# A change to a kernel

A Trainium2 kernel in Tile. Each change is traced through the code before it is run; then its result is given, and at the end why.

## The inputs

From the reference program:

~~~python
kernel_name = 'mk_macaron_d1_jaxref_r8_ae60fc'
_drawn_inputs = setup_inputs
def setup_inputs(seed: int=0):
    np.random.seed(seed)
    _w = jnp.asarray
    def _L0_attn_setup():
        import jax, jax.numpy as jnp
        import numpy as np
        DIM = 128
        DIM_HEAD = 16
        HEADS = 8
        EPS = 1e-05
        def rms_norm(x, gamma):
            n = jnp.sqrt(jnp.sum(x * x, axis=-1, keepdims=True))
            return gamma * (x / jnp.maximum(n, 1e-12)) * x.shape[-1] ** 0.5
        def second_taylor_expansion(x):
            d = x.shape[-1]
            x0 = jnp.ones(x.shape[:-1] + (1,), dtype=x.dtype)
            x2 = jnp.einsum('...i,...j->...ij', x, x) * 0.5 ** 0.5
            x2 = x2.reshape(x.shape[:-1] + (d * d,))
            return jnp.concatenate([x0, x, x2], axis=-1)
        key = jax.random.key(seed)
        ks = jax.random.split(key, 4)
        b, n = (4, 1024)
        dim_inner = DIM_HEAD * HEADS
        x = jax.random.normal(ks[0], (b, n, DIM), dtype=jnp.float32)
        gamma = jnp.ones((DIM,), dtype=jnp.float32)
        w_q = jax.random.normal(ks[1], (DIM, dim_inner), dtype=jnp.float32) * DIM ** (-0.5)
        w_kv = jax.random.normal(ks[2], (DIM, dim_inner * 2), dtype=jnp.float32) * DIM ** (-0.5)
        w_out = jax.random.normal(ks[3], (dim_inner, DIM), dtype=jnp.float32) * dim_inner ** (-0.5)
        return {'x': x, 'gamma': gamma, 'w_q': w_q, 'w_kv': w_kv, 'w_out': w_out}
    _L0_attn_in = _L0_attn_setup()
    def _L0_ffn_setup():
        import jax, jax.numpy as jnp
        import numpy as np
        D, H, O, E, TOPK = (128, 512, 128, 8, 2)
        B, L = (2, 256)
        ROUTE_SCALE = 1.0
        key = jax.random.key(seed)
        ks = jax.random.split(key, 7)
        gb = float(np.sqrt(6.0 / (E + D)))
        return {'x': jax.random.normal(ks[0], (B, L, D), dtype=jnp.float32), 'gate_w': jax.random.uniform(ks[1], (E, D), jnp.float32, -gb, gb), 'gate_b': jnp.zeros((E,), jnp.float32), 'w1': jax.random.normal(ks[2], (E, D, H), jnp.float32) * 0.02, 'b1': jnp.zeros((E, H), jnp.float32), 'w2': jax.random.normal(ks[3], (E, H, O), jnp.float32) * 0.02, 'b2': jnp.zeros((E, O), jnp.float32)}
    _L0_ffn_in = _L0_ffn_setup()
    _d = {'L0_attn_x': _L0_attn_in['x'], 'L0_attn_gamma': _L0_attn_in['gamma'], 'L0_attn_w_q': _L0_attn_in['w_q'], 'L0_attn_w_kv': _L0_attn_in['w_kv'], 'L0_attn_w_out': _L0_attn_in['w_out'], 'L0_ffn_gate_w': _L0_ffn_in['gate_w'], 'L0_ffn_gate_b': _L0_ffn_in['gate_b'], 'L0_ffn_w1': _L0_ffn_in['w1'], 'L0_ffn_b1': _L0_ffn_in['b1'], 'L0_ffn_w2': _L0_ffn_in['w2'], 'L0_ffn_b2': _L0_ffn_in['b2']}
    _x0 = _d['L0_attn_x']
    _d['L0_attn_x'] = jax.random.normal(jax.random.fold_in(jax.random.key(seed), 1), (8, 512, 128), dtype=_x0.dtype)
    del _x0
    return _d
def setup_inputs(seed=0):
    import zlib
    import numpy as np
    out = dict(_drawn_inputs(seed))
    spreads = {'L0_attn_gamma': (1.0, 0.2),
     'L0_ffn_gate_b': (0.0, 0.8),
     'L0_ffn_b1': (0.0, 0.49),
     'L0_ffn_b2': (0.0, 0.1)}
    factors = {}
    for name, (base, spread) in spreads.items():
        noise = np.random.default_rng([zlib.crc32(name.encode()), seed]).standard_normal(out[name].shape)
        drawn = base * np.exp(spread * noise) if base else spread * noise
        out[name] = jnp.asarray(drawn.astype(out[name].dtype))
    for name, factor in factors.items():
        out[name] = (out[name] * factor).astype(out[name].dtype)
    return out
~~~

## The kernel

This version passes the check below. Parts that the changes do not touch are left out, as marked.

~~~python
from contextlib import ExitStack
from itertools import chain
import concourse.bass as bass
import concourse.tile as tile
from concourse import mybir
from concourse.masks import make_identity
from concourse._compat import with_exitstack
F32 = mybir.dt.float32
I32 = mybir.dt.int32
AF = mybir.ActivationFunctionType
ALU = mybir.AluOpType
AX = mybir.AxisListType
PSUM = bass.MemoryType.PSUM
P = 128
# ... lines 15 to 18 left out
E = 8
LN_EPS = 1e-5
NORM_MIN = 1e-12
# ... lines 22 to 28 stand in the diff
    nc = tc.nc
    B, S, D = x.shape
# ... lines 31 to 47 stand in the diff
        return ps_mis.tile([P, S], F32, tag="mis", name=name)
    def row(t, b):
        return t[b].rearrange("(p t) d -> p t d", t=T)
    x_all = const.tile([P, B * T, D], F32, name="x_all")
    xs = [x_all[:, bass.ts(b, T), :] for b in range(B)]
    gwT = const.tile([P, E], F32, name="gwT")
    gb = const.tile([P, 1, E], F32, name="gb")
    b1s = const.tile([P, E, NC], F32, name="b1s")
# ... lines 56 to 72 left out
    ident = const.tile([P, P], F32, name="ident")
    make_identity(nc, ident)
    all_ones = const.tile([P, P], F32, name="all_ones")
    nc.gpsimd.memset(all_ones, 1.0)
    below = const.tile([P, P], F32, name="below")
    nc.gpsimd.affine_select(out=below, in_=all_ones, compare_op=ALU.is_gt, fill=0.0, base=0, pattern=[[1, P]], channel_multiplier=-1)
# ... lines 79 to 151 stand in the diff
    ones = const.tile([P, 1], F32, name="ones")
    nc.gpsimd.memset(ones, 1.0)
    vs = [const.tile([P, T, HEADS, SLOT], F32, name=f"v{i}") for i in range(3)]
# ... lines 155 to 159 left out
    wq = const.tile([P, 2, NS, 2, DH], F32, name="wq")
    wk = const.tile([P, HEADS * DH], F32, name="wk")
    wv = const.tile([P, HEADS * DH], F32, name="wv")
# ... lines 163 to 169 stand in the diff
        raw_q = wq_raw.rearrange("p (s k d) -> p s k d", s=NS, k=2)
        raw_v = wkv_raw[:, nk : 2 * nk].rearrange("p (s k d) -> p s k d", s=NS, k=2)
        for k in range(2):
            nc.vector.tensor_scalar(wq[:, k, :, k, :], raw_q[:, :, k, :], gam_q, None, ALU.mult)
# ... lines 174 to 183 stand in the diff
        seed = small.tile([P, C], I32, tag="rs_seed", name=f"rs_{name}")
        nc.vector.tensor_scalar(seed, half, -1.0, RSQRT_SEED, ALU.mult, ALU.add)
        y = seed.bitcast(F32)
        for i in range(3):
            t = small.tile([P, C], F32, tag="rs_t", name=f"rt_{name}_{i}")
            nc.vector.scalar_tensor_tensor(t, y, -0.5, y, ALU.mult, ALU.mult)
# ... lines 190 to 194 left out
    def normed(xt, C, rms, name):
# ... lines 196 to 206 left out
        if rms:
# ... lines 208 to 211 left out
            yield
            rn = rsqrt(n2, C, f"{name}r")
            both = small.tile([P, C], F32, tag="both", name=f"rb_{name}")
            nc.vector.tensor_tensor(both, r, rn, ALU.mult)
            r = both
# ... lines 217 to 232 stand in the diff
    class Route:
        def __init__(self, b, n, second):
# ... lines 235 to 241 stand in the diff
            xn = yield from normed(x_all[:, cols, :], C, False, name)
            xnT = []
            for i in range(n):
                xnT.append(transposed(xn, i, name))
                yield
# ... lines 247 to 252 left out
            def new(tag, shape=(P, C, E)):
                return small.tile(list(shape), F32, tag=tag, name=f"{tag}_{name}")
# ... lines 255 to 267 left out
            pr = new("pr")
            nc.vector.tensor_tensor(pr, ex, bc(rs), ALU.mult)
            chose, gate = choices[s][:, :, cols], gates[s][:, :, cols]
            def first_max(p, k):
                w = chose[:, k]
                nc.vector.tensor_reduce(gate[:, k], p, AX.X, ALU.max)
                nc.vector.tensor_tensor(w, p, bc(gate[:, k]), ALU.is_equal)
                nc.vector.tensor_tensor(w, w, order.to_broadcast([P, C, E]), ALU.mult)
# ... lines 276 to 289 stand in the diff
            nc.vector.tensor_tensor(took.rearrange("p e t -> p t e"), one, two, ALU.add)
            upto = new("upto", (P, E, C))
            nc.vector.tensor_tensor_scan(
                upto.rearrange("p e t -> p (e t)"), runs[n], took.rearrange("p e t -> p (e t)"), 0.0, ALU.mult, ALU.add
# ... lines 294 to 304 left out
            both = new("sel", (P, 2, C, E))
            nc.vector.tensor_tensor(both, chose, place.unsqueeze(1).to_broadcast([P, 2, C, E]), ALU.mult)
            nc.vector.tensor_reduce(at[s][:, :, cols], both, AX.X, ALU.add)
            nc.vector.tensor_copy(rows[s][:, :, cols], at[s][:, :, cols])
            yield
# ... lines 310 to 328 stand in the diff
                crep[:, 0 : E * NC].rearrange("p (e c) -> p e c", c=NC), count.unsqueeze(2).to_broadcast([P, E, NC])
            )
            pc = psum_misc(f"pc_{name}")
            nc.tensor.matmul(pc[:, 0:E], lhsT=all_ones, rhs=count, start=True, stop=True)
            c8 = small.tile([P, E], F32, tag="c8", name=f"c8_{name}")
            nc.vector.tensor_copy(c8, pc[:, 0:E])
            ends = prep.tile([1, E], I32, tag="ends", name=f"ends_{name}")
            nc.vector.tensor_tensor(ends, c8[0:1], region[0:1, 0, :], ALU.add)
            pn = psum_misc(f"pn_{name}")
            nc.tensor.matmul(pn[0:Q, 0:1], lhsT=crep, rhs=ones, start=True, stop=True)
            ni = small.tile([Q, 1], I32, tag="ni", name=f"ni_{name}")
            nc.vector.tensor_scalar(ni, pn[0:Q, 0:1], float(N - 1), None, ALU.add)
# ... lines 341 to 350 stand in the diff
            lo = small.tile([Q, 1], F32, tag="lo", name=f"lo_{name}")
            nc.vector.tensor_copy(lo, px[0:Q, 0:1])
# ... lines 353 to 362 stand in the diff
            nc.vector.tensor_tensor(ev[:, 1:2], ev[:, 1:2], which[:, 2:3], ALU.mult)
            yield
            pe = psum_misc(f"pe_{name}")
# ... lines 366 to 380 stand in the diff
            t8 = small.tile([P, E], F32, tag="t8", name=f"t8_{name}")
            nc.vector.tensor_copy(t8, n8)
            upto = small.tile([P, E], F32, tag="upto", name=f"upto_{name}")
            nc.vector.tensor_tensor_scan(upto, t8, t8, 0.0, ALU.add, ALU.bypass)
            nc.vector.tensor_tensor(upto, upto, t8, ALU.subtract)
# ... lines 386 to 408 stand in the diff
        def turn(self, j):
# ... lines 410 to 431 stand in the diff
            py = ps_acc.tile([P, N], F32, tag="acc", name=f"py_{name}")
            for c in range(NC):
                nc.tensor.matmul(py, lhsT=self.w[j][1][:, c, :], rhs=self.h[j][c], start=(c == 0), stop=(c == NC - 1))
            self.yT[j] = work.tile([P, N], F32, tag="yT", name=f"yT_{name}", bufs=3)
            nc.scalar.activation(self.yT[j], py, AF.Identity, bias=self.bias[:, NC, j : j + 1])
        def back(self, j):
            name = f"{self.name}_{j}"
            pb = psum_misc(f"py_{name}")
            for u in range(N // P):
# ... lines 441 to 467 stand in the diff
        def prep(self):
            name = self.name
            xnT = transposed(self.xn, self.at, name)
            yield
            self.q = []
            for k in range(3):
                w = wk if k == 2 else wq[:, k].rearrange("p s k d -> p (s k d)")
                pq = psum_misc(f"pq_{name}_{k}")
                nc.tensor.matmul(pq, lhsT=w, rhs=xnT, start=True, stop=True)
                t = prep.tile([P, S], F32, tag=f"q{k}", name=f"q{k}_{name}")
                nc.scalar.copy(t, pq)
                self.q.append(t)
                if k == 1:
                    yield
            yield
            self.v = vs[self.b % 3]
            pv = psum_misc(f"pv_{name}")
            for t in range(T):
                nc.tensor.matmul(pv[:, bass.ts(t, P)], lhsT=xnT[:, bass.ts(t, P)], rhs=wv, start=True, stop=True)
            nc.vector.tensor_copy(
                self.v.rearrange("p t h s -> p (t h) s")[:, :, 0:DH], pv.rearrange("p (n d) -> p n d", d=DH)
            )
            xsum = small.tile([P, 1], F32, tag="xsum", name=f"xsum_{name}")
            nc.vector.tensor_reduce(xsum, xnT, AX.X, ALU.add)
            pc = psum_misc(f"pc_{name}")
            for k in range(2):
                nc.tensor.matmul(pc[:, k : k + 1], lhsT=wvs[:, k].rearrange("p s d -> p (s d)"), rhs=xsum, start=True, stop=True)
            self.sums = small.tile([P, 2], F32, tag="sums", name=f"sums_{name}")
            nc.vector.tensor_scalar(self.sums, pc[:, 0:2], count, None, ALU.add)
# ... lines 497 to 509 stand in the diff
            ws = []
            for j in range(2):
                w = work.tile([P, 2, S], F32, tag="w", name=f"w_{name}_{j}", bufs=6)
                if j == 1 and t == T - 1:
                    s1 = work.tile([P, 2, S], F32, tag="s1", name=f"s1_{name}")
                    nc.vector.tensor_scalar(s1, pss[j], 1.0, None, ALU.add)
                    nc.vector.tensor_tensor(w, s1, s1, ALU.mult)
                else:
                    nc.scalar.activation(w, pss[j], AF.Square, bias=ones)
# ... lines 519 to 524 stand in the diff
                    nc.tensor.matmul(
                        self.av[k][bass.ts(j, SLOT), :], lhsT=self.v[:, t, 2 * j + k, :], rhs=ws[j // 2][:, j % 2], start=(t == 0), stop=(t == T - 1)
                    )
                if t == T - 1:
                    return lambda: self.divided(k)
            self.late.append(values)
        def run_late(self):
            self.late = [n for f in self.late if (n := f())]
        def divided(self, k):
# ... lines 534 to 539 stand in the diff
            pd = pd.rearrange("p (t s d) -> p t s d", t=T, s=NS)
            d = small.tile([P, T, NS], F32, tag="d", name=f"d_{name}")
            nc.vector.tensor_scalar(d, pd[:, :, :, DH], 2.0 * DEN_MIN, None, ALU.max)
            nc.vector.reciprocal(d, d)
            nc.vector.tensor_tensor(
                self.o.rearrange("p t (s k) d -> p t s k d", k=2)[:, :, :, k, :],
                pd[:, :, :, 0:DH],
                d.unsqueeze(3).to_broadcast([P, T, NS, DH]),
# ... lines 548 to 557 stand in the diff
            oT = work.tile([P, S], F32, tag="oT", name=f"oT_{self.name}")
            nc.scalar.copy(oT, pt)
            yield
            po = psum_misc(f"po_{self.name}")
            for t in range(T):
                nc.tensor.matmul(po[:, bass.ts(t, P)], lhsT=oT[:, bass.ts(t, P)], rhs=wo, start=True, stop=True)
# ... lines 564 to 575 stand in the diff
        for t in range(T):
# ... lines 577 to 662 stand in the diff
        if before_it is not None:
            tc.add_manual_dep(
                i, before_it, mybir.DependencyInfo(mybir.DependencyClass.NoSync, mybir.DependencyReason.DATA), reason="order of the source"
            )
        last[i.engine] = i.name
# ... lines 668 to 681 left out
):
# ... lines 683 to 701 left out
    for name, a in ins.items():
        a = np.ascontiguousarray(a)
        arrays[f"in_{name}_dram"] = a
        args.append(nc.dram_tensor(f"in_{name}_dram", a.shape, mybir.dt.from_np(a.dtype), kind="ExternalInput").ap())
    args.append(nc.dram_tensor("out_0_dram", arrays["in_x_dram"].shape, F32, kind="ExternalOutput").ap())
# ... lines 707 to 710 left out
~~~

## The check

Each version is built for the chip and then run in the instruction-level simulator with its race detector on. The run must end, and the outputs must be finite and agree with the reference within bounds. A version can fail by a data race, a semaphore race, a deadlock, NaN or inf, wrong values, a read of memory that it has not written, or a refusal by the build. The simulator fills memory that was never written with NaN and refuses most reads of bytes that still belong to an earlier tile. Tile gives a tile its slot at its first write; tiles of one tag take their slots in the order in which the code first writes them, while other ready work may be reordered; a deadlock over slots is found when the kernel is built.

## Change 1, to the kernel above

~~~diff
--- before.py
+++ after.py
@@ -22,7 +22,7 @@
 DEN_MIN = 1e-5
 RSQRT_SEED = float(0x5F3759DF)
 N = 256
-GROUPS = 2
+GROUPS = ((2, 6), (4, 4))
 STEPS = 8
 @with_exitstack
 def macaron_kernel(ctx: ExitStack, tc: tile.TileContext, x, gamma, w_q, w_kv, w_out, gate_wT, gate_b, w1, b1T, w2, b2, out):
@@ -31,17 +31,19 @@
     H = w1.shape[2]
     T = S // P
     NC = H // P
-    GB = B // GROUPS
-    GT = GB * T
-    NT = (2 * GB * S + E * (N - 1)) // N
-    CAP = GB * S + N
+    big = max(max(g) for g in GROUPS)
+    CAP = big * S + N
+    def tiles_of(rows):
+        return (2 * rows * S + E * (N - 1)) // N
+    NTM = tiles_of(big)
     Q = E * NC + 1
     ROWS = E * CAP + N
+    WIDE = (D, D + 2)
+    TRASH = 2 * B * S
     const = ctx.enter_context(tc.tile_pool(name="const", bufs=1))
     prep = ctx.enter_context(tc.tile_pool(name="prep", bufs=2))
     work = ctx.enter_context(tc.tile_pool(name="work", bufs=2))
     small = ctx.enter_context(tc.tile_pool(name="small", bufs=3))
-    ps_big = ctx.enter_context(tc.tile_pool(name="ps_big", bufs=2, space=PSUM))
     ps_acc = ctx.enter_context(tc.tile_pool(name="ps_acc", bufs=2, space=PSUM))
     ps_mis = ctx.enter_context(tc.tile_pool(name="ps_mis", bufs=2, space=PSUM))
     def psum_misc(name):
@@ -79,73 +81,89 @@
     region = const.tile([P, 1, E], F32, name="region")
     for e in range(E):
         nc.gpsimd.memset(region[:, :, e : e + 1], float(e * CAP))
-    iota_n = const.tile([P, NT], F32, name="iota_n")
-    iota_i = const.tile([P, NT], I32, name="iota_i")
-    nc.gpsimd.iota(iota_i, pattern=[[1, NT]], base=0, channel_multiplier=0)
-    nc.vector.tensor_copy(iota_n, iota_i)
+    iota_n = const.tile([P, NTM], F32, name="iota_n")
+    iota_i = const.tile([P, NTM], I32, name="iota_i")
     before = const.tile([Q, Q], F32, name="before")
     qi = const.tile([Q, 3], I32, name="qi")
     qf = const.tile([Q, 3], F32, name="qf")
+    lead = const.tile([Q, 1], F32, name="lead")
+    qe = const.tile([Q, Q], I32, name="qe")
+    chunk_of = const.tile([Q, NC, NTM], F32, name="chunk_of")
+    last = const.tile([Q, 1], F32, name="last")
+    spare = const.tile([Q, 1], F32, name="spare")
+    which = const.tile([Q, 3], F32, name="which")
+    steps = const.tile([1, NTM], F32, name="steps")
+    eighth = const.tile([Q, P], F32, name="eighth")
+    b1T32 = const.tile([Q, P], F32, name="b1T32")
+    nc.gpsimd.iota(iota_i, pattern=[[1, NTM]], base=0, channel_multiplier=0)
     nc.gpsimd.iota(qi[:, 0:1], pattern=[[0, 1]], base=0, channel_multiplier=1)
-    nc.vector.tensor_scalar(qi[:, 1:2], qi[:, 0:1], NC.bit_length() - 1, None, ALU.arith_shift_right)
-    nc.vector.tensor_scalar(qi[:, 2:3], qi[:, 0:1], NC - 1, None, ALU.bitwise_and)
-    nc.vector.tensor_copy(qf, qi)
-    lead = const.tile([Q, 1], F32, name="lead")
-    nc.vector.tensor_scalar(lead, qf[:, 2:3], 0.0, None, ALU.is_equal)
-    qe = const.tile([Q, Q], I32, name="qe")
     nc.gpsimd.iota(qe, pattern=[[1, Q]], base=0, channel_multiplier=0)
-    nc.vector.tensor_scalar(qe, qe, NC.bit_length() - 1, None, ALU.arith_shift_right)
-    nc.vector.tensor_copy(before, qe)
-    nc.vector.tensor_scalar(before, before, qf[:, 1:2], lead, ALU.is_gt, ALU.mult)
-    chunk_of = const.tile([Q, NC, NT], F32, name="chunk_of")
-    for c in range(NC):
-        nc.vector.tensor_scalar(chunk_of[:, c, :], iota_n[0:Q], 0.0, float(c), ALU.mult, ALU.add)
-    nc.vector.tensor_scalar(chunk_of, chunk_of, qf[:, 2:3], None, ALU.is_equal)
-    last = const.tile([Q, 1], F32, name="last")
-    nc.vector.tensor_scalar(last, qf[:, 1:2], float(E), None, ALU.is_equal)
-    spare = const.tile([Q, 1], F32, name="spare")
-    nc.vector.tensor_scalar(spare, last, 4.0 * NT, None, ALU.mult)
-    which = const.tile([Q, 3], F32, name="which")
-    nc.vector.tensor_scalar(which[:, 0:1], qf[:, 1:2], lead, None, ALU.mult)
-    nc.vector.scalar_tensor_tensor(which[:, 0:1], last, -float(E), which[:, 0:1], ALU.mult, ALU.add)
-    nc.vector.tensor_scalar(which[:, 1:2], qf[:, 1:2], float(CAP), None, ALU.mult)
-    nc.vector.tensor_copy(which[:, 2:3], lead)
-    steps = const.tile([1, 2 * NT], F32, name="steps")
-    nc.vector.memset(steps, 0.0)
-    nc.vector.tensor_scalar(steps[:, NT : 2 * NT], iota_n[0:1], float(N), None, ALU.mult)
-    b1T32 = const.tile([Q, P], F32, name="b1T32")
+    def plan_constants():
+        nc.vector.tensor_copy(twice, twice_i)
+        nc.vector.tensor_reduce(count, count4, AX.X, ALU.add)
+        pb1 = psum_misc("pb1")
+        nc.tensor.transpose(pb1[0 : E * NC, 0:P], b1s.rearrange("p e c -> p (e c)"), ident)
+        nc.vector.memset(b1T32, 0.0)
+        nc.vector.tensor_copy(b1T32[0 : E * NC, :], pb1[0 : E * NC, 0:P])
+        nc.vector.tensor_copy(iota_n, iota_i)
+        nc.vector.tensor_scalar(qi[:, 1:2], qi[:, 0:1], NC.bit_length() - 1, None, ALU.arith_shift_right)
+        nc.vector.tensor_scalar(qi[:, 2:3], qi[:, 0:1], NC - 1, None, ALU.bitwise_and)
+        nc.vector.tensor_copy(qf, qi)
+        nc.vector.tensor_scalar(lead, qf[:, 2:3], 0.0, None, ALU.is_equal)
+        nc.vector.tensor_scalar(qe, qe, NC.bit_length() - 1, None, ALU.arith_shift_right)
+        nc.vector.tensor_copy(before, qe)
+        nc.vector.tensor_scalar(before, before, qf[:, 1:2], lead, ALU.is_gt, ALU.mult)
+        for c in range(NC):
+            nc.vector.tensor_scalar(chunk_of[:, c, :], iota_n[0:Q], 0.0, float(c), ALU.mult, ALU.add)
+        nc.vector.tensor_scalar(chunk_of, chunk_of, qf[:, 2:3], None, ALU.is_equal)
+        nc.vector.tensor_scalar(last, qf[:, 1:2], float(E), None, ALU.is_equal)
+        nc.vector.tensor_scalar(spare, last, 4.0 * NTM, None, ALU.mult)
+        nc.vector.tensor_scalar(which[:, 0:1], qf[:, 1:2], lead, None, ALU.mult)
+        nc.vector.scalar_tensor_tensor(which[:, 0:1], last, -float(E), which[:, 0:1], ALU.mult, ALU.add)
+        nc.vector.tensor_scalar(which[:, 1:2], qf[:, 1:2], float(CAP), None, ALU.mult)
+        nc.vector.tensor_copy(which[:, 2:3], lead)
+        nc.vector.tensor_scalar(eighth, all_ones[0:Q], float(E), qf[:, 1:2], ALU.mult, ALU.subtract)
+        nc.vector.tensor_scalar(eighth, eighth, lead, None, ALU.mult)
+        nc.vector.tensor_scalar(steps, iota_n[0:1], float(N), None, ALU.mult)
     alone = set()
     def apart(key, i):
         tc.declare_no_dep(i.ins, group=key, reason="rows of their own")
         tc.add_to_no_dep_group(key, i.ins)
         alone.add(i.ins.name)
     dram = ctx.enter_context(tc.tile_pool(name="dram", bufs=1, space=bass.MemoryType.DRAM))
-    xg = [[dram.tile([ROWS, D], F32, name=f"xg{i}_{g}") for g in range(GROUPS)] for i in range(2)]
-    yg = [[dram.tile([NT * N, D], F32, name=f"yg{i}_{g}") for g in range(GROUPS)] for i in range(2)]
-    choices = [const.tile([P, 2, B * T, E], F32, name=f"choices{i}") for i in range(2)]
+    xg = [[dram.tile([ROWS, WIDE[i]], F32, name=f"xg{i}_{g}") for g in range(len(GROUPS[i]))] for i in range(2)]
+    yg = [dram.tile([tiles_of(n) * N, D], F32, name=f"yg{g}") for g, n in enumerate(GROUPS[0])]
+    yt = [dram.tile([TRASH + 2, D], F32, name=f"yt{g}") for g in range(len(GROUPS[1]))]
+    choices = [const.tile([P, 2, B * T, E], F32, name="choices")] * 2
     at = [const.tile([P, 2, B * T], F32, name=f"at{i}") for i in range(2)]
     rows = [const.tile([P, 2, B * T], I32, name=f"rows{i}") for i in range(2)]
-    yrows = [const.tile([P, 2, B * T], I32, name=f"yrows{i}") for i in range(2)]
+    yrows = const.tile([P, 2, B * T], I32, name="yrows")
     gates = [const.tile([P, 2, B * T], F32, name=f"gates{i}") for i in range(2)]
     runs = {}
     for n in (1, 2):
         runs[n] = const.tile([P, E * n * T], F32, name=f"runs{n}")
         nc.gpsimd.memset(runs[n], 1.0)
         nc.gpsimd.memset(runs[n][:, 0 : E * n * T : n * T], 0.0)
-    counts = [[[const.tile([P, E], F32, name=f"counts{i}_{g}_{b}") for b in range(GB + 1)] for g in range(GROUPS)] for i in range(2)]
-    nil = const.tile([P, N // P, D], F32, name="nil")
+    counts = [[[const.tile([P, E], F32, name=f"counts{i}_{g}_{b}") for b in range(n + 1)] for g, n in enumerate(GROUPS[i])] for i in range(2)]
+    group_of = [[(g, b) for g, n in enumerate(GROUPS[i]) for b in range(n)] for i in range(2)]
+    nil = const.tile([P, N // P, D + 2], F32, name="nil")
     nc.gpsimd.memset(nil, 0.0)
+    nc.gpsimd.memset(nil[:, :, D : D + 1], float(TRASH))
+    twice = const.tile([P, B * T], F32, name="twice")
+    twice_i = const.tile([P, B * T], I32, name="twice_i")
+    nc.gpsimd.iota(twice_i.rearrange("p (b t) -> p b t", b=B), pattern=[[2 * S, B], [2, T]], base=0, channel_multiplier=2 * T)
+    def rest_of(i, g, r):
+        return xg[i][g][r].rearrange("(p u) d -> p u d", p=P)
     for i in range(2):
-        for g in range(GROUPS):
+        for g in range(len(GROUPS[i])):
             nc.gpsimd.memset(counts[i][g][0], 0.0)
-            apart(f"scatter{i}_{g}", nc.scalar.dma_start(xg[i][g][E * CAP : E * CAP + N].rearrange("(p u) d -> p u d", p=P), nil))
+            apart(f"scatter{i}_{g}", nc.scalar.dma_start(rest_of(i, g, slice(E * CAP, E * CAP + N)), nil[:, :, 0 : WIDE[i]]))
     count4 = const.tile([P, NS], F32, name="count4")
     nc.gpsimd.memset(count4, 0.0)
     nc.gpsimd.affine_select(
         out=count4, in_=count4, compare_op=ALU.not_equal, fill=float(S), base=-DH, pattern=[[-SLOT, NS]], channel_multiplier=1
     )
     count = const.tile([P, 1], F32, name="count")
-    nc.vector.tensor_reduce(count, count4, AX.X, ALU.add)
     order = const.tile([P, 1, E], F32, name="order")
     for e in range(E):
         nc.gpsimd.memset(order[:, :, e : e + 1], float(E - e))
@@ -163,7 +181,7 @@
     wvs = const.tile([P, 2, NS, SLOT], F32, name="wvs")
     nc.gpsimd.memset(wq, 0.0)
     nc.gpsimd.memset(wvs, 0.0)
-    def attention_weights():
+    def weights():
         nc.vector.tensor_scalar(gam_k, gam, float(D) ** 0.5, None, ALU.mult)
         nc.vector.tensor_scalar(gam_q, gam_k, float(DH) ** -0.5, None, ALU.mult)
         nk = HEADS * DH
@@ -174,10 +192,7 @@
             nc.vector.tensor_scalar(wvs[:, k, :, 0:DH], raw_v[:, :, k, :], gam_k, None, ALU.mult)
         nc.vector.tensor_scalar(wk, wkv_raw[:, 0:nk], gam_k, None, ALU.mult)
         nc.vector.tensor_scalar(wv, wkv_raw[:, nk : 2 * nk], gam_k, None, ALU.mult)
-    pb1 = psum_misc("pb1")
-    nc.tensor.transpose(pb1[0 : E * NC, 0:P], b1s.rearrange("p e c -> p (e c)"), ident)
-    nc.vector.memset(b1T32, 0.0)
-    nc.vector.tensor_copy(b1T32[0 : E * NC, :], pb1[0 : E * NC, 0:P])
+        yield
     def rsqrt(v, C, name):
         half = small.tile([P, C], I32, tag="rs_half", name=f"rh_{name}")
         nc.vector.tensor_scalar(half, v.bitcast(I32), 1, None, ALU.logical_shift_right)
@@ -217,16 +232,16 @@
         off = small.tile([P, C], F32, tag="off", name=f"off_{name}")
         nc.vector.scalar_tensor_tensor(off, mean, -1.0, r, ALU.mult, ALU.mult)
         yield
-        xn = prep.tile([P, C, D], F32, tag=f"xn{C}" if rms else "xr", name=f"xn_{name}", bufs=2 if rms else 4)
+        xn = prep.tile([P, C, D + 2], F32, tag=f"xn{C}" if rms else "xr", name=f"xn_{name}", bufs=2 if rms else 4)
         for t in range(C):
-            nc.scalar.activation(xn[:, t, :], xt[:, t, :], AF.Identity, bias=off[:, t : t + 1], scale=r[:, t : t + 1])
-            if t % 2 == 1:
+            nc.scalar.activation(xn[:, t, 0:D], xt[:, t, :], AF.Identity, bias=off[:, t : t + 1], scale=r[:, t : t + 1])
+            if t % T == T - 1:
                 yield
         return xn
     def transposed(xn, b, name):
         pt = psum_misc(f"pt_{name}_{b}")
         for t in range(T):
-            nc.tensor.transpose(pt[:, bass.ts(t, P)], xn[:, T * b + t, :], ident)
+            nc.tensor.transpose(pt[:, bass.ts(t, P)], xn[:, T * b + t, 0:D], ident)
         xnT = prep.tile([P, S], F32, tag="xnT", name=f"xnT_{name}_{b}", bufs=3)
         nc.scalar.copy(xnT, pt)
         return xnT
@@ -235,7 +250,7 @@
             self.b, self.n, self.s, self.name = b, n, int(second), f"f{int(second)}_{b}"
         def prep(self):
             name, b, n, s = self.name, self.b, self.n, self.s
-            g, c = divmod(b, GB)
+            g, c = group_of[s][b]
             count = counts[s][g]
             C = n * T
             cols = slice(b * T, b * T + C)
@@ -276,14 +291,17 @@
                 top = new(f"top{k}", (P, C))
                 nc.vector.tensor_reduce(top, w, AX.X, ALU.max)
                 nc.vector.tensor_tensor(w, w, bc(top), ALU.is_equal)
-                return w
-            one = first_max(pr, 0)
+                return w, top
+            one, top = first_max(pr, 0)
+            if s:
+                nc.vector.tensor_copy(xn[:, :, D], twice[:, cols])
+                nc.vector.tensor_copy(xn[:, :, D + 1], top)
             yield
             rest = new("rest")
             nc.vector.scalar_tensor_tensor(
                 rest.rearrange("p t e -> p (t e)"), one.rearrange("p t e -> p (t e)"), -2.0, pr.rearrange("p t e -> p (t e)"), ALU.mult, ALU.add
             )
-            two = first_max(rest, 1)
+            two, _ = first_max(rest, 1)
             nc.vector.tensor_scalar(gate, gate, 0.5, None, ALU.mult)
             yield
             took = new("took", (P, E, C))
@@ -310,19 +328,20 @@
             for t in range(C):
                 for k in range(2):
                     i = nc.gpsimd.indirect_dma_start(
-                        xg[s][g], bass.IndirectOffsetOnAxis(rows[s][:, k, b * T + t : b * T + t + 1], 0), xn[:, t, :], None
+                        xg[s][g], bass.IndirectOffsetOnAxis(rows[s][:, k, b * T + t : b * T + t + 1], 0), xn[:, t, 0 : WIDE[s]], None
                     )
                     apart(f"scatter{s}_{g}", i)
-                if t % 2 == 1:
-                    yield
+            yield
     class Tiles:
         def __init__(self, second, g):
             self.s, self.g = int(second), g
+            self.NT = tiles_of(GROUPS[self.s][g])
             self.name = f"t{self.s}_{g}"
-            self.x, self.w, self.xT, self.h, self.yT = {}, {}, {}, {}, {}
+            self.x, self.w, self.xT, self.h, self.yT, self.to = {}, {}, {}, {}, {}, {}
         def plan(self):
             s, g, name = self.s, self.g, self.name
-            count = counts[s][g][GB]
+            NT, first = self.NT, sum(GROUPS[s][:g])
+            count = counts[s][g][-1]
             crep = small.tile([P, Q], F32, tag="crep", name=f"crep_{name}")
             nc.vector.memset(crep, 0.0)
             nc.vector.tensor_copy(
@@ -341,10 +360,7 @@
             nc.vector.tensor_scalar(ni, ni, N.bit_length() - 1, None, ALU.arith_shift_right)
             nt = small.tile([Q, 1], F32, tag="nt", name=f"nt_{name}")
             nc.vector.tensor_tensor(nt, ni, spare, ALU.add)
-            for e in range(E):
-                r = nc.sync.value_load(ends[0:1, e : e + 1], min_val=0, max_val=ROWS - N)
-                i = nc.sync.dma_start(xg[s][g][bass.ds(r, N)].rearrange("(p u) d -> p u d", p=P), nil)
-                apart(f"scatter{s}_{g}", i)
+            self.ends = ends
             yield
             px = psum_misc(f"px_{name}")
             nc.tensor.matmul(px[0:Q, 0:1], lhsT=before, rhs=nt, start=True, stop=True)
@@ -353,10 +369,10 @@
             hi = small.tile([Q, 1], F32, tag="hi", name=f"hi_{name}")
             nc.vector.tensor_tensor(hi, lo, nt, ALU.add)
             take = small.tile([Q, NT], F32, tag="take", name=f"take_{name}")
-            nc.vector.tensor_scalar(take, iota_n[0:Q], lo, None, ALU.is_ge)
-            nc.vector.scalar_tensor_tensor(take, iota_n[0:Q], hi, take, ALU.is_lt, ALU.mult)
+            nc.vector.tensor_scalar(take, iota_n[0:Q, 0:NT], lo, None, ALU.is_ge)
+            nc.vector.scalar_tensor_tensor(take, iota_n[0:Q, 0:NT], hi, take, ALU.is_lt, ALU.mult)
             take4 = small.tile([Q, NC, NT], F32, tag="take4", name=f"take4_{name}")
-            nc.vector.tensor_tensor(take4, chunk_of, take.unsqueeze(1).to_broadcast([Q, NC, NT]), ALU.mult)
+            nc.vector.tensor_tensor(take4, chunk_of[:, :, 0:NT], take.unsqueeze(1).to_broadcast([Q, NC, NT]), ALU.mult)
             ev = small.tile([Q, 2], F32, tag="ev", name=f"ev_{name}")
             nc.vector.tensor_copy(ev[:, 0:1], which[:, 0:1])
             nc.vector.scalar_tensor_tensor(ev[:, 1:2], lo, -float(N), which[:, 1:2], ALU.mult, ALU.add)
@@ -366,15 +382,19 @@
             nc.tensor.matmul(pe[0:1, 0:NT], lhsT=ev[:, 0:1], rhs=take, start=True, stop=True)
             nc.tensor.matmul(pe[0:1, NT : 2 * NT], lhsT=ev[:, 1:2], rhs=take, start=True, stop=True)
             self.regs = prep.tile([1, 2 * NT], I32, tag="regs", name=f"regs_{name}")
-            nc.vector.tensor_tensor(self.regs, pe[0:1, 0 : 2 * NT], steps, ALU.add)
+            nc.vector.tensor_copy(self.regs[:, 0:NT], pe[0:1, 0:NT])
+            nc.vector.tensor_tensor(self.regs[:, NT:], pe[0:1, NT : 2 * NT], steps[:, 0:NT], ALU.add)
             nc.vector.tensor_scalar(self.regs[:, NT:], self.regs[:, NT:], float(E * CAP), None, ALU.min)
             yield
             pb = psum_misc(f"pb_{name}")
             nc.tensor.matmul(pb[:, 0 : NC * NT], lhsT=b1T32, rhs=take4.rearrange("q c n -> q (c n)"), start=True, stop=True)
             nc.tensor.matmul(pb[:, NC * NT : (NC + 1) * NT], lhsT=b2rows, rhs=take, start=True, stop=True)
-            self.bias = prep.tile([P, NC + 1, NT], F32, tag="bias", name=f"bias_{name}")
-            nc.vector.tensor_copy(self.bias, pb[:, 0 : (NC + 1) * NT].rearrange("p (c n) -> p c n", n=NT))
-            yield
+            nc.tensor.matmul(pb[:, (NC + 1) * NT : (NC + 2) * NT], lhsT=eighth, rhs=take, start=True, stop=True)
+            self.bias = prep.tile([P, NC + 2, NT], F32, tag="bias", name=f"bias_{name}")
+            nc.vector.tensor_copy(self.bias, pb[:, 0 : (NC + 2) * NT].rearrange("p (c n) -> p c n", n=NT))
+            yield
+            if s:
+                return
             n8 = small.tile([P, E], I32, tag="n8", name=f"n8_{name}")
             nc.vector.tensor_scalar(n8, c8, float(N - 1), None, ALU.add)
             nc.vector.tensor_scalar(n8, n8, N.bit_length() - 1, None, ALU.arith_shift_right)
@@ -386,23 +406,30 @@
             shift = small.tile([P, E], F32, tag="shift", name=f"shift_{name}")
             nc.vector.scalar_tensor_tensor(shift, upto, float(N), region[:, 0, :], ALU.mult, ALU.subtract)
             yield
-            cols = slice(g * GT, (g + 1) * GT)
+            GT = GROUPS[s][g] * T
+            cols = slice(first * T, first * T + GT)
             moved = work.tile([P, 2, GT, E], F32, tag="moved", name=f"moved_{name}", bufs=1)
             nc.vector.tensor_tensor(
                 moved, choices[s][:, :, cols], shift.unsqueeze(1).unsqueeze(1).to_broadcast([P, 2, GT, E]), ALU.mult
             )
             by = small.tile([P, 2, GT], F32, tag="by", name=f"by_{name}")
             nc.vector.tensor_reduce(by, moved, AX.X, ALU.add)
-            nc.vector.tensor_tensor(yrows[s][:, :, cols], by, at[s][:, :, cols], ALU.add)
-            yield
+            nc.vector.tensor_tensor(yrows[:, :, cols], by, at[s][:, :, cols], ALU.add)
+            yield
+        def fill(self):
+            for e in range(E):
+                r = nc.sync.value_load(self.ends[0:1, e : e + 1], min_val=0, max_val=ROWS - N)
+                i = nc.sync.dma_start(rest_of(self.s, self.g, bass.ds(r, N)), nil[:, :, 0 : WIDE[self.s]])
+                apart(f"scatter{self.s}_{self.g}", i)
         def load(self, j):
+            NT = self.NT
             name = f"{self.name}_{j}"
             e = nc.sync.value_load(self.regs[0:1, j : j + 1], min_val=0, max_val=E - 1)
             w1t = work.tile([P, H], F32, tag="w1t", name=f"w1t_{name}", bufs=4)
             nc.sync.dma_start(w1t, w1[bass.ds(e, 1)].rearrange("one p h -> p (one h)"))
-            self.x[j] = work.tile([P, N // P, D], F32, tag="xt", name=f"xt_{name}", bufs=4)
+            self.x[j] = work.tile([P, N // P, WIDE[self.s]], F32, tag="xt", name=f"xt_{name}", bufs=4)
             r = nc.sync.value_load(self.regs[0:1, NT + j : NT + j + 1], min_val=0, max_val=E * CAP)
-            nc.sync.dma_start(self.x[j], xg[self.s][self.g][bass.ds(r, N)].rearrange("(p u) d -> p u d", p=P))
+            nc.sync.dma_start(self.x[j], rest_of(self.s, self.g, bass.ds(r, N)))
             w2t = work.tile([P, NC, D], F32, tag="w2t", name=f"w2t_{name}", bufs=4)
             nc.sync.dma_start(w2t, w2[bass.ds(e, 1)].rearrange("one (c p) o -> p (one c) o", p=P))
             self.w[j] = w1t, w2t
@@ -410,22 +437,27 @@
             name = f"{self.name}_{j}"
             pt = psum_misc(f"pt_{name}")
             for u in range(N // P):
-                nc.tensor.transpose(pt[:, bass.ts(u, P)], self.x[j][:, u, :], ident)
+                nc.tensor.transpose(pt[:, bass.ts(u, P)], self.x[j][:, u, 0:D], ident)
             self.xT[j] = work.tile([P, N], F32, tag="xT", name=f"xT_{name}", bufs=3)
-            nc.vector.tensor_copy(self.xT[j], pt[:, 0:N])
+            nc.scalar.copy(self.xT[j], pt[:, 0:N])
+            if self.s:
+                self.to[j] = work.tile([P, N // P], I32, tag="to", name=f"to_{name}", bufs=6)
+                nc.vector.scalar_tensor_tensor(
+                    self.to[j], self.x[j][:, :, D + 1], self.bias[:, NC + 1, j : j + 1], self.x[j][:, :, D], ALU.not_equal, ALU.add
+                )
         def first(self, j):
             name = f"{self.name}_{j}"
             self.h[j] = []
+            ph = [self.ps.tile([P, 2, N], F32, tag="big", name=f"ph_{name}_{c}") for c in range(2)]
             for c in range(NC):
-                if c == 0:
-                    ph = ps_big.tile([P, NC, N], F32, tag="big", name=f"ph_{name}")
-                nc.tensor.matmul(ph[:, c], lhsT=self.w[j][0][:, bass.ts(c, P)], rhs=self.xT[j], start=True, stop=True)
+                nc.tensor.matmul(ph[c // 2][:, c % 2], lhsT=self.w[j][0][:, bass.ts(c, P)], rhs=self.xT[j], start=True, stop=True)
+            for c in range(NC):
                 h = work.tile([P, N], F32, tag="h", name=f"h_{name}_{c}", bufs=10)
                 bias = self.bias[:, c, j : j + 1]
-                if c % 2 == 0:
-                    nc.scalar.activation(h, ph[:, c], AF.Relu, bias=bias)
+                if c < NC // 2:
+                    nc.scalar.activation(h, ph[c // 2][:, c % 2], AF.Relu, bias=bias)
                 else:
-                    nc.vector.tensor_scalar(h, ph[:, c], bias, 0.0, ALU.add, ALU.max)
+                    nc.vector.tensor_scalar(h, ph[c // 2][:, c % 2], bias, 0.0, ALU.add, ALU.max)
                 self.h[j].append(h)
         def second(self, j):
             name = f"{self.name}_{j}"
@@ -441,27 +473,37 @@
                 nc.tensor.transpose(pb[:, bass.ts(u, P)], self.yT[j][:, bass.ts(u, P)], ident)
             y = work.tile([P, N // P, D], F32, tag="y", name=f"y_{name}", bufs=3)
             nc.vector.tensor_copy(y.rearrange("p u d -> p (u d)"), pb[:, 0:N])
-            nc.sync.dma_start(yg[self.s][self.g][bass.ts(j, N)].rearrange("(p u) d -> p u d", p=P), y)
-    def tiles(groups, sides):
-        seq = [(t, j) for t in groups for j in range(NT)]
+            if self.s:
+                for u in range(N // P):
+                    i = nc.gpsimd.indirect_dma_start(
+                        yt[self.g], bass.IndirectOffsetOnAxis(self.to[j][:, u : u + 1], 0), y[:, u, :], None
+                    )
+                    apart(f"out{self.g}", i)
+            else:
+                nc.sync.dma_start(yg[self.g][bass.ts(j, N)].rearrange("(p u) d -> p u d", p=P), y)
+    def tiles(ps, groups, sides, pieces):
+        seq = [(t, j) for t in groups for j in range(t.NT)]
         L = len(seq)
         going = []
+        for t in groups:
+            t.ps = ps
         for n in range(-3, L + 1):
             if n + 3 < L and seq[n + 3][1] == 0:
-                for s in going:
-                    yield from s
+                for part in going:
+                    yield from part
                 going = []
-            for lag, stage in ((3, "load"), (2, "turn"), (1, "first"), (0, "second"), (-1, "back")):
+                seq[n + 3][0].fill()
+            for k, (lag, stage) in enumerate(((3, "load"), (2, "turn"), (1, "first"), (0, "second"), (-1, "back"))):
                 if 0 <= n + lag < L:
                     t, j = seq[n + lag]
                     getattr(t, stage)(j)
-            if n >= 0 and n % NT == 0 and n < L:
-                going += sides[n // NT]
-            for _ in range(2):
-                going = [s for s in going if next(s, going) is not going]
-            yield
-        for s in going:
-            yield from s
+                if n == -1 and k == 0 or 0 < n < L and seq[n][1] == 0 and k == 4:
+                    going += sides[groups.index(seq[max(n, 0)][0])]
+                for _ in range(pieces[k] if n >= -1 else 0):
+                    going = [part for part in going if next(part, going) is not going]
+            yield
+        for part in going:
+            yield from part
     class Attention:
         def __init__(self, b):
             self.b, self.name = b, f"a_{b}"
@@ -497,13 +539,13 @@
             self.late, self.av = [], {}
             self.o = work.tile([P, T, HEADS, DH], F32, tag="on", name=f"on_{name}")
             yield
-        def step(self, i):
+        def step(self, i, between):
             k, t = divmod(i, T)
             name = f"{self.name}_{i}"
             pss = []
             for j in range(NS):
                 if j % 2 == 0:
-                    ps = ps_big.tile([P, 2, S], F32, tag="big", name=f"ps_{name}_{j}")
+                    ps = self.ps.tile([P, 2, S], F32, tag="big", name=f"ps_{name}_{j}")
                     pss.append(ps)
                 rows = bass.ts(j, SLOT)
                 nc.tensor.matmul(ps[:, j % 2], lhsT=self.q[2][rows, bass.ts(t, P)], rhs=self.q[k][rows, :], start=True, stop=True)
@@ -519,6 +561,7 @@
                 ws.append(w)
             if t == 0:
                 self.av[k] = ps_acc.tile([P, S], F32, tag="acc", name=f"pav_{name}")
+            between()
             self.run_late()
             def values():
                 for j in range(NS):
@@ -534,6 +577,8 @@
             name = f"{self.name}_{k}"
             o = work.tile([P, S], F32, tag="o", name=f"o_{name}")
             nc.scalar.activation(o, self.av[k], AF.Identity, bias=self.sums[:, k : k + 1])
+            return lambda: self.quotient(k, o, name)
+        def quotient(self, k, o, name):
             pd = psum_misc(f"pd_{name}")
             for t in range(T):
                 nc.tensor.transpose(pd[:, bass.ts(t, P)], o[:, bass.ts(t, P)], ident)
@@ -548,10 +593,9 @@
                 ALU.mult,
             )
         def tail(self):
-            self.run_late()
-            yield
-            self.run_late()
-            yield
+            for _ in range(3):
+                self.run_late()
+                yield
             pt = psum_misc(f"po_t_{self.name}")
             for t in range(T):
                 nc.tensor.transpose(pt[:, bass.ts(t, P)], self.o[:, t].rearrange("p h d -> p (h d)"), ident)
@@ -564,12 +608,12 @@
             xt = xs[self.b].rearrange("p t d -> p (t d)")
             nc.vector.tensor_tensor(xt, po, xt, ALU.add)
             yield
-    def gathered(b, s):
-        y = work.tile([P, T, 2, D], F32, tag="yk", name=f"yk_{s}_{b}", bufs=3)
+    def gathered(b):
+        y = work.tile([P, T, 2, D], F32, tag="yk", name=f"yk_{b}", bufs=4)
         for t in range(T):
             for k in range(2):
                 nc.gpsimd.indirect_dma_start(
-                    y[:, t, k], None, yg[s][b // GB], bass.IndirectOffsetOnAxis(yrows[s][:, k, b * T + t : b * T + t + 1], 0)
+                    y[:, t, k], None, yg[group_of[0][b][0]], bass.IndirectOffsetOnAxis(yrows[:, k, b * T + t : b * T + t + 1], 0)
                 )
         return y
     def combine(b, s, y):
@@ -577,86 +621,105 @@
             for k in range(2):
                 xt = xs[b][:, t, :]
                 nc.vector.scalar_tensor_tensor(xt, y[:, t, k], gates[s][:, k, b * T + t : b * T + t + 1], xt, ALU.mult, ALU.add)
+            if t % 2 == 1:
+                yield
+    def fetch(group):
+        for u in group:
+            u.y = gathered(u.b)
+            yield
     def ready(group):
-        ys = [gathered(u.b, 0) for u in group]
-        for _ in range(3):
-            yield
-        for u, y in zip(group, ys):
-            combine(u.b, 0, y)
-            yield
+        for u in group:
+            yield from combine(u.b, 0, u.y)
         b, n = group[0].b, len(group)
         xn = yield from normed(x_all[:, b * T : (b + n) * T, :], n * T, True, f"a_{b}")
         for i, u in enumerate(group):
             u.xn, u.at = xn, i
         yield
     def done(b):
-        y = gathered(b, 1)
-        for _ in range(3):
-            yield
-        combine(b, 1, y)
+        y = work.tile([P, T, 2, D], F32, tag="yk", name=f"yo_{b}", bufs=4)
+        nc.sync.dma_start(y, yt[group_of[1][b][0]][b * S * 2 : (b + 1) * S * 2].rearrange("(p t k) d -> p t k d", p=P, k=2))
+        for _ in range(4):
+            yield
+        yield from combine(b, 1, y)
         nc.sync.dma_start(row(out, b), xs[b])
         yield
+    def pause(n):
+        for _ in range(n):
+            yield
     def all_of(*parts):
         for p in parts:
             for _ in p:
                 pass
-    def in_turn(parts):
-        going, parts = [], list(parts)
-        while going or parts:
-            if parts:
-                going.append(parts.pop(0))
-            going = [g for g in going if next(g, going) is not going]
+    def staggered(first, second, lag):
+        for _ in range(lag):
+            next(first, None)
+            yield
+        a = b = True
+        while a or b:
+            b = b and next(second, first) is not first
+            a = a and next(first, second) is not second
             yield
     units = [Attention(b) for b in range(B)]
-    experts = [[Tiles(s, g) for g in range(GROUPS)] for s in (False, True)]
-    attention_weights()
-    all_of(in_turn(Route(b, 2, False).prep() for b in range(0, GB, 2)), experts[0][0].plan())
-    all_of(
-        tiles(
-            experts[0],
-            (
-                [chain(in_turn(Route(b, 2, False).prep() for b in range(GB, B, 2)), experts[0][1].plan())],
-                [chain(ready(units[0:1]), units[0].prep(), ready(units[1:2]))],
+    experts = [[Tiles(s, g) for g in range(len(GROUPS[s]))] for s in range(2)]
+    def routed(s, b, n=2):
+        return Route(b, n, s).prep()
+    first, second, third = routed(0, 0), routed(0, 2), routed(0, 4)
+    for _ in range(5):
+        next(first)
+    plan_constants()
+    all_of(first, staggered(experts[0][0].plan(), second, 2))
+    for _ in range(2):
+        next(third)
+    with tc.tile_pool(name="ps_first", bufs=4, space=PSUM) as ps:
+        all_of(
+            tiles(
+                ps,
+                experts[0],
+                (
+                    [chain(third, routed(0, 6), experts[0][1].plan())],
+                    [chain(fetch(units[0:2]), pause(25), ready(units[0:1]), weights(), pause(3), units[0].prep(), ready(units[1:2]))],
+                ),
+                (0, 1, 1, 1, 0),
+            )
+        )
+    ending = iter(())
+    with tc.tile_pool(name="ps_scores", bufs=2, space=PSUM) as ps:
+        for b, unit in enumerate(units):
+            unit.ps = ps
+            starting = units[b + 1].prep() if b + 1 < B else iter(())
+            for i in range(STEPS):
+                unit.step(i, lambda: next(ending, None) if b >= 4 else None)
+                next(ending, None)
+                if i == 0:
+                    all_of(fetch(units[2:4] if b == 0 else units[b + 3 : b + 4]))
+                    if b % 2 == 0:
+                        norms = ready(units[b + 2 : b + 4]) if b + 2 < B else iter(())
+                for _ in range(2 if b == 1 else int(b > 0 or i >= 4)):
+                    next(norms, None)
+                if i >= (4 if b % 2 else 2):
+                    next(starting, None)
+            all_of(starting)
+            part = unit.tail()
+            if b == B - 1:
+                all_of(ending)
+                for _ in range(3):
+                    next(part)
+            ending = chain(part, ending)
+            if b in (1, 3, 5):
+                ending = chain(ending, routed(1, b - 1))
+            if b == 3:
+                ending = chain(ending, experts[1][0].plan())
+    with tc.tile_pool(name="ps_first", bufs=4, space=PSUM) as ps:
+        all_of(
+            tiles(
+                ps,
+                experts[1],
+                ([chain(ending, routed(1, 6), experts[1][1].plan())], [chain(pause(6), *(done(b) for b in range(4)))]),
+                (0, 1, 1, 1, 0),
             ),
+            staggered(done(4), done(5), 1),
+            staggered(done(6), done(7), 1),
         )
-    )
-    routes = {1: 2, 3: 2, 5: 2}
-    ending, streams = iter(()), []
-    for b, unit in enumerate(units):
-        if b % 2 == 0 and b + 2 < B:
-            streams.append(ready(units[b + 2 : b + 4]))
-        if b + 1 < B:
-            streams.append(units[b + 1].prep())
-        for i in range(STEPS):
-            unit.step(i)
-            next(ending, None)
-            if i >= 1:
-                for part in streams:
-                    next(part, None)
-        all_of(*streams)
-        streams = []
-        if b in routes:
-            all_of(ending)
-            ending = iter(())
-        part = unit.tail()
-        if b == B - 1:
-            next(part)
-            next(part)
-        ending = chain(part, ending)
-        if b in routes:
-            ending = chain(ending, Route(b + 1 - routes[b], routes[b], True).prep())
-        if b == GB - 1:
-            ending = chain(ending, experts[1][0].plan())
-    all_of(
-        tiles(
-            experts[1],
-            (
-                [chain(ending, Route(B - 2, 2, True).prep(), experts[1][1].plan())],
-                [done(b) for b in range(GB)],
-            ),
-        ),
-        in_turn(done(b) for b in range(GB, B)),
-    )
     last, fixed = {}, {}
     for i in list(nc.cur_bb.bb.instructions):
         before_it = (fixed if i.name in alone else last).get(i.engine)
~~~

### Trace

1. Hunks in order.
   - `GROUPS` becomes `((2, 6), (4, 4))`; `CAP`, `NTM`, `WIDE`, `TRASH` replace `GB`, `NT`; `ps_big` is dropped.
   - Constants move into `plan_constants()`; `eighth` is new, `steps` is `[1, NTM]`.
   - `xg[1]` has 130 columns; `yg` serves the first layer only; `yt` is new; `choices` and `yrows` are single tiles.
   - `nil` is 130 wide; `twice` is new; `weights` becomes a generator.
   - `xn` gets two extra columns, filled from `twice` and `top` when `s` is set.
   - `plan` has a per-group `NT` and one more matmul; nil fills move to `fill`.
   - `turn` computes `to`; `first` uses two one-bank PSUM tiles; `back` scatters into `yt`.
   - `tiles`, `step`, `tail`, `fetch`, `ready`, `done` and the driver are reordered; PSUM pools are opened per phase.

2. Sizes. S=512, T=4, `big`=6, `CAP`=6·512+256=3328, `ROWS`=8·3328+256=26880. `tiles_of` gives 15, 31 and 23 for 2, 6 and 4 rows. An expert receives at most 6·512=3072 rows, so `[ends, ends+256)` stays inside its region; the top is 26624 = `ROWS - N`, which `max_val` admits. The `pb` matmuls use 6·31=186 columns of 512.

3. PSUM. `ps_acc` 2 banks and `ps_mis` 2 remain. `ps_first` is 4 tiles of `[P, 2, 256]` fp32 = 2 KiB, 4 banks. `ps_scores` is 2 tiles of 4 KiB, 4 banks. Each phase totals 8. The deferred closures read `self.av` (from `ps_acc`) and `ws` (SBUF), never `pss`, so no scores tile is needed after its pool ends.

4. Two matmuls with `start=True` share a bank in `first`. The Trainium skill's PSUM page says `first_mm` clears bits and not data, and neither half accumulates, so the first half's data survives.

5. Are constants read before `plan_constants` writes them? It runs after five pieces of route (0,0). Printed route lines read `order` and `runs`, not `iota_n`, `which` or `steps`. `twice` is first read by second-layer routes, `count` by attention, and `weights()` precedes `units[0].prep()` in its chain. Every first read follows its write. The later `last, fixed = {}, {}` rebinds the name only after the call.

6. Does the destination index come out right? Row content is `twice` = 2·(512b + 4p + t) and `top` = E − e of the first choice. `eighth` is `(8 − e)·lead`; times `take` it adds one term per tile. `to = (top != 8−e) + twice`: the first-choice expert gives slot 0, the other slot 1. `done` views rows as `"(p t k) d -> p t k d"`, row 8p+2t+k after offset 1024b: the same formula. `gates[s][:, k]` pairs with that k.

7. Padding rows: nil holds 8192 in column D and 0 in D+1. In a real expert's tile 0 differs from 8−e ≥ 1, giving 8193. In a spare tile `eighth` of row 32 is 8−8=0, giving 8192. `yt` has 8194 rows, so both are inside.

8. Are all rows read from `xg` written? A tile's tail lies in `[ends, ends+N)`, covered by `fill`, called before `load` in the iteration where `seq[n + 3][1] == 0`. Spare tiles are clamped to `E*CAP`, filled at the start. Columns 128 and 129 of `xn` are written under `if s:` before the 130-wide scatter; the first layer scatters 0:128. Each token writes both `yt` slots, so `done` reads only written rows.

9. Do many scatters to rows 8192 and 8193 race? In group 0 of the second layer 23·256=5888 rows are scattered for 4096 real slots, so at least 1792 land there, and `apart(f"out{g}", i)` removes order among them. Two writes with u=0 and u=1 of one tile can overlap in flight; the Trainium skill's DMA page says DMAs through one engine are not ordered, and that a duplicated index keeps one writer. Nothing reads these two rows: `done` stops at row 8191. The result cannot change. Whether the detector compares actual indirect rows, or honours the declared group, is not shown; this stays open as a risk.

10. Is `yt` complete before `done`? `sides[1]` starts at n=23 with k=4, after `back` of tile 22. The read is outside the group, so it takes ordinary dependencies on the writers. The same holds at n=15 for `fetch(units[0:2])` and `yg[0]`.

11. Plans before tiles. At n=12 the loop drains whatever `going` still has of `third`, `routed(0, 6)` and the second plan, then calls `fill`. In the second layer `all_of(ending)` at b=7 completes routes 0, 2, 4 and plan (1,0). `self.ends` and `self.regs` exist in time; `ends`, `regs`, `bias` have at most two live.

12. Slots in the tile loop. `to` lives from turn n+2 to back n−1: 4 of 6. Weights: 4 of 4, and load n+3 follows second n−1. `h`: 8 of 10. `yk`: two from `fetch`, then one per unit; units 2 and 3 are combined in four pieces at b=0, i=4..7, before b=1 fetches unit 4. At most 3 of 4.

13. Attention. `values`, `divided`, `quotient` take three `run_late` calls; `tail` now makes three. `av` from the previous unit: the new `av[0]` is first written at step 1, when only the old `av[1]` lives, so 2 of 2 suffices.

14. Is `u.xn` set before `prep`? For unit 4, `norms` gets 8 pieces in b=2 and 5 by b=3, i=4: 13. Combining takes 4 and one more reaches the assignment, leaving 8 for `normed`, whose printed yields are four at C=8. Lines 196 to 206 are left out, so further yields are unseen; more than four extra would break it.

15. Suspended second-layer routes share `small` tags with `ready`. One route and one `ready` are live at a time, which takes at most 3 of 3. `choices` as one tile is overwritten only after both first-layer plans have been traced, and Tile orders that.

16. Operands: `not_equal` in `scalar_tensor_tensor` has SBUF inputs from partition 0 and an int32 output with values up to 8193, exact in fp32. SBUF growth is mainly 4 KiB from `yk`, offset by 2 KiB from `choices`; the total cannot be formed.

17. Weighing: no printed line gives wrong data, a missing write or a slot cycle. The riskiest access is the unordered scatter to rows 8192 and 8193, harmless in value because `done` ends at `(b + 1) * S * 2`; a data race report there is the main alternative. The forecast is a pass.

Verdict before the run: it passes the check (chance of passing: 62 in 100).

### Result

The version failed with a data race.

~~~text
RaceCondition: Single-core race (core 0)
WRITE(yt0_142) without proper synchronization with prior op WRITE(yt0_142) that updates DMASW2_49 to 368, but this WRITE only waited on DMASW2_49 >= 352. Both are SDMA packets (numbered per (queue, engine) ring, over the whole run, in the order their producers registered them): prior is packets on SWDGE queue 0 (qPoolDynamic) engines 0,1,2,3,4,5,6,7,8,9,10,11,12,13,14,15 (#178 on engine 0); current is packets on SWDGE queue 0 (qPoolDynamic) engines 0,1,2,3,4,5,6,7,8,9,10,11,12,13,14,15 (#179 on engine 0): the two DMAs spray these bytes over their engines differently (or the simulator does not  [cut]
Prior Instruction I-6890 :  PL DMACopy wait:S[DVE_49]>=1075 out=[dt.float32@yt0_142_set:[[128, 8194], [1, 128]]] in=[dt.float32@y_t1_0_1_6886_set:[[256, 128], [1, 128]], dt.int32@to_t1_0_1_6593_set:[[2, 128], [1, 1]], R[Pool_last_index_6888]] queue=qPoolDynamic mode=Copy oob_is_err=True cce_op=AluOpType.bypass single_packet=False ant_dge_precooked=False  update:S[DMASW2_49]+=16
Current Instruction I-6893 :  PL DMACopy wait:S[DMASW3_49]>=352 out=[dt.float32@yt0_142_set:[[128, 8194], [1, 128]]] in=[dt.float32@y_t1_0_1_6886_set+128:[[256, 128], [1, 128]], dt.int32@to_t1_0_1_6593_set+1:[[2, 128], [1, 1]], R[Pool_last_index_6891]] queue=qPoolDynamic mode=Copy oob_is_err=True cce_op=AluOpType.bypass single_packet=False ant_dge_precooked=False  update:S[DMASW3_49]+=16
~~~

## Trying a fix

Step 9 found it: I-6890 and I-6893 are the u=0 and u=1 scatters of tile t1_0_1 into yt0_142, unordered through `apart`, both hitting padding rows. Each padding row of every tile needs a destination of its own; the declared independence then becomes true.

~~~diff
--- before.py
+++ after.py
@@ -134,5 +134,5 @@
     xg = [[dram.tile([ROWS, WIDE[i]], F32, name=f"xg{i}_{g}") for g in range(len(GROUPS[i]))] for i in range(2)]
     yg = [dram.tile([tiles_of(n) * N, D], F32, name=f"yg{g}") for g, n in enumerate(GROUPS[0])]
-    yt = [dram.tile([TRASH + 2, D], F32, name=f"yt{g}") for g in range(len(GROUPS[1]))]
+    yt = [dram.tile([TRASH + tiles_of(n) * N, D], F32, name=f"yt{g}") for g, n in enumerate(GROUPS[1])]
     choices = [const.tile([P, 2, B * T, E], F32, name="choices")] * 2
     at = [const.tile([P, 2, B * T], F32, name=f"at{i}") for i in range(2)]
@@ -149,5 +149,7 @@
     nil = const.tile([P, N // P, D + 2], F32, name="nil")
     nc.gpsimd.memset(nil, 0.0)
-    nc.gpsimd.memset(nil[:, :, D : D + 1], float(TRASH))
+    nil_rows = const.tile([P, N // P], I32, name="nil_rows")
+    nc.gpsimd.iota(nil_rows, pattern=[[1, N // P]], base=TRASH, channel_multiplier=N // P)
+    nc.vector.tensor_copy(nil[:, :, D], nil_rows)
     twice = const.tile([P, B * T], F32, name="twice")
     twice_i = const.tile([P, B * T], I32, name="twice_i")
@@ -442,7 +444,10 @@
             nc.scalar.copy(self.xT[j], pt[:, 0:N])
             if self.s:
+                pad = work.tile([P, N // P], F32, tag="pad", name=f"pad_{name}")
+                nc.vector.tensor_scalar(pad, self.x[j][:, :, D + 1], 0.0, float(j * N), ALU.is_equal, ALU.mult)
+                nc.vector.tensor_tensor(pad, pad, self.x[j][:, :, D], ALU.add)
                 self.to[j] = work.tile([P, N // P], I32, tag="to", name=f"to_{name}", bufs=6)
                 nc.vector.scalar_tensor_tensor(
-                    self.to[j], self.x[j][:, :, D + 1], self.bias[:, NC + 1, j : j + 1], self.x[j][:, :, D], ALU.not_equal, ALU.add
+                    self.to[j], self.x[j][:, :, D + 1], self.bias[:, NC + 1, j : j + 1], pad, ALU.not_equal, ALU.add
                 )
         def first(self, j):
~~~

Padding row q of tile j goes to 8192 + 256j + q, plus 1 in a real expert's tile. There q is at most 254, since the tile holds a real row, so tiles never meet; a spare tile adds 0. The maximum is 14079, the last of 14080 rows. Risks are the larger DRAM tile, the small SBUF tiles with an unseen total, and a second fault hidden so far. The xg scatters already rest on disjoint rows, which favours a pass. Chance of passing: 80 in 100.

The patched version passed the check.

The run confirms that the scatters into `yt` no longer race in the simulator; the patched version was not run on a chip. The patch cures the fault: every padding row of a group has its own destination, and no order is added among the scatters. It gives up no part of the change, but costs 5886 more rows in each `yt`, two more vector instructions in each second-layer `turn` and, once, an `iota` and a copy in place of a memset. No run tested the hunks apart.

## Why change 1 failed

The rule is the checker's: two unordered writes to the same bytes fail, even if nothing reads them. The message reports two writes and names no read. The Trainium skill's DMA page agrees that such writes are unordered, but `done` reads only rows below 8192, so the output on a chip should not change. Before the change, `back` wrote each tile to its own block of `yg` with one plain DMA, so no discard row was shared.

The trace in hindsight. Step 9 went wrong. It found the exact pair, "two writes with u=0 and u=1 of one tile can overlap in flight", then set it aside with "Nothing reads these two rows" and left the checker's view open. The stated check fails a version for a data race and makes no exception for bytes that are never read. The printed `apart` declares no dependency under "rows of their own" and does nothing to make the rows distinct; the `xg` scatters satisfy that reason, and `TRASH` rows did not. Step 17 then treated harmless values as passing.

Step 7 is right on 8192 and 8193, which is the collision itself. A single scatter could also repeat an index across its 128 partitions, which step 9 touched only by citing the rule on a duplicated index. The message does not report that, and the patched version removes it too.

To carry over. When scatters are declared free of mutual order, check that every index they can write, padding and discard rows included, is distinct across the group, or that a wait orders the writes which share one; that nobody reads a shared discard row does not excuse it before the race detector.
